# A change to a kernel

A Trainium2 kernel in Tile for eight cores. Each change is traced through the code before it is run; then its result is given, and at the end why.

## The inputs

From the reference program:

~~~python
kernel_name = 'mk_adaln_d1_jaxref_r8_bed3bb'
_drawn_inputs = setup_float32
def setup_float32(seed: int=0):
    np.random.seed(seed)
    _w = jnp.asarray
    def _L0_attn_setup():
        import math
        import jax, jax.numpy as jnp
        import numpy as np
        B, S, D, H = (2, 256, 128, 16)
        HD = D // H
        key = jax.random.key(0)
        k1, k2, k3 = jax.random.split(key, 3)
        h = jax.random.normal(k1, (B, S, D), dtype=jnp.float32)
        Wqvk = jax.random.normal(k2, (D, 3 * D), dtype=jnp.float32) * (1.0 / math.sqrt(D))
        Wo = jax.random.normal(k3, (D, D), dtype=jnp.float32) * (1.0 / math.sqrt(D))
        return {'h': h, 'Wqvk': Wqvk, 'Wo': Wo}
    _L0_attn_in = _L0_attn_setup()
    def _L0_ffn_setup():
        import jax, jax.numpy as jnp
        import numpy as np
        B, S, D = (2, 256, 128)
        E, H, K = (8, 704, 2)
        N_RESERVED = 4
        key = jax.random.key(0)
        ks = jax.random.split(key, 5)
        scale = 0.02
        x = jax.random.normal(ks[0], (B, S, D), dtype=jnp.float32)
        gate_w = jax.random.normal(ks[1], (E, D), dtype=jnp.float32) * scale
        w1 = jax.random.normal(ks[2], (E, D, H), dtype=jnp.float32) * scale
        w3 = jax.random.normal(ks[3], (E, D, H), dtype=jnp.float32) * scale
        w2 = jax.random.normal(ks[4], (E, H, D), dtype=jnp.float32) * scale
        return {'x': x, 'gate_w': gate_w, 'w1': w1, 'w2': w2, 'w3': w3}
    _L0_ffn_in = _L0_ffn_setup()
    _L0_c = _w((lambda *s: np.random.randn(*s).astype(np.float32) * 0.05)(8, 128))
    _L0_wmod = _w((lambda *s: np.random.randn(*s).astype(np.float32) * 0.05)(128, 6 * 128) * 128 ** (-0.5))
    _d = {'L0_attn_h': _L0_attn_in['h'], 'L0_attn_Wqvk': _L0_attn_in['Wqvk'], 'L0_attn_Wo': _L0_attn_in['Wo'], 'L0_ffn_gate_w': _L0_ffn_in['gate_w'], 'L0_ffn_w1': _L0_ffn_in['w1'], 'L0_ffn_w2': _L0_ffn_in['w2'], 'L0_ffn_w3': _L0_ffn_in['w3'], 'L0_c': _L0_c, 'L0_wmod': _L0_wmod}
    _x0 = _d['L0_attn_h']
    _d['L0_attn_h'] = jax.random.normal(jax.random.fold_in(jax.random.key(0), 1), (8, 256, 128), dtype=_x0.dtype)
    del _x0
    return _d
def setup_float32(seed=0):
    import zlib
    import numpy as np
    out = dict(_drawn_inputs(seed))
    spreads = {}
    factors = {'L0_ffn_gate_w': 8.0, 'L0_ffn_w1': 8.0, 'L0_ffn_w2': 8.0, 'L0_ffn_w3': 8.0}
    for name, (base, spread) in spreads.items():
        noise = np.random.default_rng([zlib.crc32(name.encode()), seed]).standard_normal(out[name].shape)
        drawn = base * np.exp(spread * noise) if base else spread * noise
        out[name] = jnp.asarray(drawn.astype(out[name].dtype))
    for name, factor in factors.items():
        out[name] = (out[name] * factor).astype(out[name].dtype)
    return out
def setup_inputs():
    return {k: jnp.asarray(v).astype(jnp.bfloat16) for k, v in setup_float32(0).items()}
~~~

## The kernel

This version passes the check below.

~~~python
from contextlib import ExitStack
import numpy as np
from concourse import mybir, bass
CORES = ("core_a", "core_b", "hbm")
BF = mybir.dt.bfloat16
F32 = mybir.dt.float32
ALU = mybir.AluOpType
ACTF = mybir.ActivationFunctionType
X = mybir.AxisListType.X
E, H, NCH = 4, 704, 22
SCALE = 128.0 ** -0.5
def input_shard_spec():
    return {"L0_attn_h": (CORES, None, None), "L0_c": (CORES, None)}
def bc(ap, axis, n):
    ap = ap.unsqueeze(axis)
    shape = list(ap.shape)
    shape[axis] = n
    return ap.to_broadcast(shape)
def kernel(tc, ins, outs):
    nc = tc.nc
    out = outs[0]
    x, Wqvk, Wo = ins["L0_attn_h"], ins["L0_attn_Wqvk"], ins["L0_attn_Wo"]
    gw, w1, w2, w3 = ins["L0_ffn_gate_w"], ins["L0_ffn_w1"], ins["L0_ffn_w2"], ins["L0_ffn_w3"]
    c, wmod = ins["L0_c"], ins["L0_wmod"]
    V, S, G, T = nc.vector, nc.scalar, nc.gpsimd, nc.tensor
    with tc.sbuf_pool(name="sb", bufs=1) as sb, tc.psum_pool(name="ps", bufs=1) as ps, ExitStack() as ctx:
        _n = [0]
        ps2 = [None]
        ctx1 = ctx.enter_context(ExitStack())
        ctx2 = ctx.enter_context(ExitStack())
        def t_(shape, dt=BF, name=None):
            return sb.tile(shape, dt, name=name)
        def tmp(shape, dt=F32):
            _n[0] += 1
            return sb.tile(shape, dt, name=f"tmp{_n[0]}")
        def p_(tag, shape, dt=F32, pool=None):
            _n[0] += 1
            pool = ps if tag in ("sA", "sB") else ps2[0]
            if pool is None:
                pool = ps2[0] = ctx2.enter_context(tc.psum_pool(name="ps2", bufs=1))
            return pool.tile(shape, dt, name=f"ps{_n[0]}", tag=tag, bufs=1)
        xs = t_([128, 2, 128], BF, "xs")
        ccol = t_([128, 1], BF, "ccol")
        wm = t_([128, 768], BF, "wm")
        wq = t_([128, 384], BF, "wq")
        wo = t_([128, 128], BF, "wo")
        gwb = t_([128, 4], BF, "gwb")
        w1s = t_([128, E, H], BF, "w1s")
        w3s = t_([128, E, H], BF, "w3s")
        w2s = t_([128, NCH, 128], BF, "w2s")
        every = [t_([128, 8, 128], BF, f"every{i}") for i in range(2)]
        idb = t_([128, 128], BF, "idb")
        idf = tmp([128, 128])
        msk = t_([128, 128], BF, "msk")
        wqm = t_([128, 4, 128], BF, "wqm")
        vaug = t_([128, 2, 16, 9], BF, "vaug")
        half = tmp([128, 1])
        w2g = t_([128, NCH + 2, 128], BF, "w2g")
        w1f = w1s[:].rearrange("p e h -> p (e h)")
        w3f = w3s[:].rearrange("p e h -> p (e h)")
        ET = mybir.EngineType
        with tc.manual_schedule(engines={ET.PE, ET.DVE, ET.Activation, ET.Pool, ET.SP}), \
                tc.collective(replica_groups=[list(range(8))], shared_outs=[every[0][:], every[1][:]], sems=2) as cc:
            nc.sync.dma_start(out=xs[:], in_=x[0].rearrange("(t p) d -> p t d", p=128))
            nc.scalar.dma_start(out=ccol[:], in_=c.rearrange("o d -> d o"))
            nc.sync.dma_start(out=wm[:], in_=wmod[:, :])
            nc.sync.dma_start(out=wq[:], in_=Wqvk[:, :])
            nc.sync.dma_start(out=w1s[:], in_=w1[0:4].rearrange("e d h -> d e h"))
            nc.sync.dma_start(out=w3s[:], in_=w3[0:4].rearrange("e d h -> d e h"))
            nc.sync.dma_start(out=wo[:], in_=Wo[:, :])
            nc.sync.dma_start(out=gwb[:], in_=gw[0:4, :].rearrange("e d -> d e"))
            w2v = w2[0:4].rearrange("e h d -> (e h) d").rearrange("(c p) d -> p c d", p=128)
            nc.sync.dma_start(out=w2s[:, 0:11, :], in_=w2v[:, 0:11, :])
            nc.sync.dma_start(out=w2s[:, 11:22, :], in_=w2v[:, 11:22, :])
            S.preload_act_table_set("exp_and_others")
            zt = t_([128, 512], BF, "zt")
            V.memset(zt[:], 0.0)
            V.memset(idb[:], 1.0)
            V.memset(msk[:], 0.0)
            V.memset(half[:], -0.5)
            sts = [tmp([128, 9]) for _ in range(4)]
            for st in sts:
                V.memset(st[:, 6:8], 0.0)
                V.memset(st[:, 8:9], 128 * 1e-5)
            for e in range(E):
                V.memset(w2g[0:64, 6 * e, :] if e % 2 else w2g[64:128, 6 * e + 5, :], 0.0)
            V.memset(wqm[:], 0.0)
            V.memset(vaug[:, :, :, 8:9], 1.0)
            G.affine_select(idb[:], idb[:], [[1, 128]], ALU.is_equal, 0.0, base=0, channel_multiplier=-1)
            G.affine_select(msk[:], msk[:], [[1, 128]], ALU.is_ge, -1.0e30, base=0, channel_multiplier=-1)
            G.tensor_copy(idf[:], idb[:])
            def ln_stats(k, src):
                mv, rs = tmp([128, 2]), tmp([128, 1])
                V.bn_stats(sts[k][:, 0:6], src)
                V.bn_aggr(mv[:], sts[k][:])
                G.tensor_tensor(rs[:], mv[:, 1:2], half[:], ALU.pow)
                return mv, rs
            def premask(s_p):
                for gg in range(2):
                    T.matmul(s_p[:, gg, :], lhsT=idb[:], rhs=bc(msk[:], 1, 4), start=True, stop=False)
            def warm(ap, n=1):
                for _ in range(n):
                    T.matmul(ap, lhsT=zt[:, 0:128], rhs=zt[:], start=True, stop=True)
            sA, sB = p_("sA", [128, 2, 512]), p_("sB", [128, 2, 512])
            warm(sA[:, 0, :], 3)
            premask(sA)
            premask(sB)
            ps1 = ctx1.enter_context(tc.psum_pool(name="ps1", bufs=1))
            def b_(k, shape, dt=F32):
                _n[0] += 1
                return ps1.tile(shape, dt, name=f"b{_n[0]}", tag=f"b{k}", bufs=1)
            ln1 = [None, None]
            ln1[0] = ln_stats(0, xs[:, 0, :])
            th, sc = tmp([128, 1]), tmp([128, 1])
            S.activation(th[:], ccol[:], ACTF.Tanh, scale=0.5)
            V.scalar_tensor_tensor(sc[:], th[:], 1.0, ccol[:], ALU.add, ALU.mult)
            s3 = t_([128, 3], BF, "s3")
            r1, r2 = tmp([128, 1]), tmp([128, 1])
            st1, mv1, rs1 = sts[1], tmp([128, 2]), tmp([128, 1])
            V.bn_stats(st1[:, 0:6], xs[:, 1, :])
            V.tensor_copy(s3[:, 0:1], sc[:])
            V.bn_aggr(mv1[:], st1[:])
            V.tensor_tensor(r1[:], sc[:], s3[:, 0:1], ALU.subtract)
            G.tensor_tensor(rs1[:], mv1[:, 1:2], half[:], ALU.pow)
            ln1[1] = (mv1, rs1)
            mcol_p = b_(1, [128, 4])
            wrm = b_(4, [128, 512])
            for k, j in enumerate((1, 4, 0, 3)):
                T.matmul(mcol_p[:, k:k + 1], lhsT=wm[:, j * 128:(j + 1) * 128], rhs=s3[:, 0:1], start=True, stop=True)
            for j in range(4):
                S.copy(wqm[:].rearrange("p j (g jj e) -> p j g jj e", g=4, jj=4)[:, j, :, j, :],
                       wq[:, 0:128].rearrange("p (g jj e) -> p g jj e", g=4, jj=4)[:, :, j, :])
            mcol = tmp([128, 4])
            CA, CB, SA, SB = (mcol[:, k:k + 1] for k in range(4))
            hT, kT, qm, xns, hps = [], [], [], [], []
            for i in range(2):
                xns.append(t_([128, 128], BF, f"xn{i}"))
                hps.append(b_(2 + i, [128, 128], BF))
                hT.append(t_([128, 128], BF, f"hT{i}"))
                qm.append(t_([128, 4, 128], BF, f"qm{i}"))
                kT.append(t_([128, 128], BF, f"kT{i}"))
            def xnorm(i):
                mv, rs = ln1[i]
                V.tensor_scalar(xns[i][:], xs[:, i, :], mv[:, 0:1], rs[:], ALU.subtract, ALU.mult)
                T.transpose(hps[i][:], xns[i][:], idb[:])
            warm(wrm[:], 1)
            xnorm(0)
            warm(wrm[:], 1)
            V.tensor_scalar(mcol[:, 0:2], mcol_p[:, 0:2], 0.5, 1.0, ALU.mult, ALU.add)
            V.tensor_scalar(mcol[:, 2:4], mcol_p[:, 2:4], 0.5, None, ALU.mult)
            V.tensor_copy(s3[:, 1:2], r1[:])
            xnorm(1)
            V.tensor_tensor(r2[:], r1[:], s3[:, 1:2], ALU.subtract)
            V.tensor_scalar(hT[0][:], hps[0][:], CA, SA, ALU.mult, ALU.add)
            S.activation(hT[1][:], hps[1][:], ACTF.Identity, scale=CA, bias=SA)
            V.tensor_copy(s3[:, 2:3], r2[:])
            k0 = b_(1, [128, 128])
            T.matmul(k0[:], lhsT=wq[:, 256:384], rhs=hT[0][:], start=True, stop=True)
            qa = b_(2, [128, 256])
            for j in range(2):
                T.matmul(qa[:, j * 128:(j + 1) * 128], lhsT=wqm[:, j, :], rhs=hT[0][:], start=True, stop=True)
            qb = b_(3, [128, 256])
            for j in range(2):
                T.matmul(qb[:, j * 128:(j + 1) * 128], lhsT=wqm[:, j + 2, :], rhs=hT[0][:], start=True, stop=True)
            k1 = b_(1, [128, 128])
            T.matmul(k1[:], lhsT=wq[:, 256:384], rhs=hT[1][:], start=True, stop=True)
            v0 = b_(4, [128, 128])
            T.matmul(v0[:], lhsT=hT[0][:], rhs=wq[:, 128:256], start=True, stop=True)
            S.copy(kT[0][:], k0[:])
            V.tensor_copy(qm[0][:, 0:2, :].rearrange("p j s -> p (j s)"), qa[:])
            S.copy(qm[0][:, 2:4, :].rearrange("p j s -> p (j s)"), qb[:])
            q1 = b_(2, [128, 512])
            for j in range(4):
                T.matmul(q1[:, j * 128:(j + 1) * 128], lhsT=wqm[:, j, :], rhs=hT[1][:], start=True, stop=True)
            V.tensor_copy(kT[1][:], k1[:])
            V.tensor_copy(qm[1][:].rearrange("p j s -> p (j s)"), q1[:])
            V.tensor_copy(vaug[:, 0, :, 0:8], v0[:].rearrange("p (h e) -> p h e", e=8))
            P = {}
            def score_mm(s_p, i, tt, gp, masked):
                for gg in range(2):
                    g = 2 * gp + gg
                    T.matmul(s_p[:, gg, :], lhsT=kT[tt][32 * g:32 * g + 32, :],
                             rhs=qm[i][32 * g:32 * g + 32].rearrange("p j s -> p (j s)"), start=not masked, stop=True)
            def expo(s_p, i, tt, gp):
                pt = t_([128, 8, 128], BF, f"P{i}{tt}{gp}")
                S.activation(pt[:].rearrange("p h s -> p (h s)"), s_p[:].rearrange("p a b -> p (a b)"), ACTF.Exp, scale=SCALE)
                P[(i, tt, gp)] = pt
            def av(o_p, i, gp):
                tts = [0] if i == 0 else [1, 0]
                for k in range(8):
                    h = 8 * gp + k
                    for n, tt in enumerate(tts):
                        T.matmul(o_p[:, h, :], lhsT=P[(i, tt, gp)][:, k, :], rhs=vaug[:, tt, h, :],
                                 start=(n == 0), stop=(n == len(tts) - 1))
            rds, flags = {}, {}
            ons, oTs, x2, lns, xn2s, h2, h2f, cws = {}, {}, {}, {}, {}, {}, {}, {}
            def normalize(i, o_p):
                on = t_([128, 16, 8], BF, f"on{i}")
                rd = tmp([128, 16])
                V.reciprocal(rd[:], o_p[:, :, 8])
                rds[i] = rd
                V.tensor_tensor(on[:], o_p[:, :, 0:8], bc(rd[:], 2, 8), ALU.mult)
                ons[i] = on
            def mid_t(i):
                oT_p = p_("m", [128, 128], BF)
                T.transpose(oT_p[:], ons[i][:].rearrange("p h e -> p (h e)"), idb[:])
                oT = t_([128, 128], BF, f"oT{i}")
                V.tensor_copy(oT[:], oT_p[:])
                oTs[i] = oT
            def mid_wo(i):
                wo_p = p_("m", [128, 128])
                T.matmul(wo_p[:], lhsT=oTs[i][:], rhs=wog[:], start=True, stop=True)
                x2[i] = tmp([128, 128])
                V.tensor_tensor(x2[i][:], wo_p[:], xs[:, i, :], ALU.add)
            def mid_ln(i):
                lns[i] = ln_stats(2 + i, x2[i][:])
            def mid_xn(i):
                mv, rs = lns[i]
                xn2s[i] = tmp([128, 128])
                V.tensor_scalar(xn2s[i][:], x2[i][:], mv[:, 0:1], rs[:], ALU.subtract, ALU.mult)
            def mid_h(i):
                hp = p_("m", [128, 128])
                T.transpose(hp[:], xn2s[i][:], idf[:])
                h2[i] = t_([128, 128], BF, f"h2{i}")
                V.tensor_scalar(h2[i][:], hp[:], CB, SB, ALU.mult, ALU.add)
                h2f[i] = tmp([128, 128])
                S.activation(h2f[i][:], hp[:], ACTF.Identity, scale=CB, bias=SB)
            gst = {}
            def gate(i, stage):
                if stage == 0:
                    lg_p = p_("m", [128, 4])
                    T.matmul(lg_p[:], lhsT=h2f[i][:], rhs=gwT[:], start=True, stop=True)
                    lg = lgs[i]
                    V.tensor_copy(lg[:, 0:4], lg_p[:])
                    gst[i] = [tmp([128, 8]), tmp([128, 1]), tmp([128, 4]), tmp([128, 4]), tmp([128, 4])]
                    cws[i] = tmp([128, 4])
                    return
                m8, hs, dl, th_, mk = gst[i]
                lg = lgs[i]
                if stage == 1:
                    V.max(m8[:], lg[:])
                elif stage == 2:
                    V.tensor_tensor(hs[:], m8[:, 0:1], m8[:, 1:2], ALU.add)
                    V.tensor_scalar(mk[:], lg[:, 0:4], m8[:, 1:2], 0.5, ALU.is_ge, ALU.mult)
                elif stage == 5:
                    S.activation(th_[:], dl[:], ACTF.Tanh, scale=0.5)
                elif stage == 3:
                    V.scalar_tensor_tensor(dl[:], lg[:, 0:4], 2.0, hs[:].to_broadcast([128, 4]), ALU.mult, ALU.subtract)
                elif stage == 4:
                    V.scalar_tensor_tensor(cws[i][:], th_[:], 1.0, mk[:], ALU.add, ALU.mult)
            def check(i):
                rd, top, ne, bad = rds[i], tmp([128, 16]), tmp([128, 16]), tmp([128, 1])
                V.tensor_scalar(top[:], rd[:], 1.0e30, None, ALU.min)
                V.scalar_tensor_tensor(ne[:], rd[:], 1.0e-30, top[:], ALU.max, ALU.not_equal, accum_out=bad[:])
                cnt = p_("m", [1, 1])
                T.matmul(cnt[:], lhsT=bad[:], rhs=onef[:], start=True, stop=True)
                fi = t_([1, 1], mybir.dt.int32, f"flag{i}")
                V.tensor_scalar(fi[:], cnt[:], 0.5, None, ALU.is_gt)
                flags[i] = fi
            def exact(i):
                T_, nh = 128 * (i + 1), 4 // (i + 1)
                oall = tmp([128, 16, 9])
                S.preload_act_table_set("exp_and_others")
                for h0 in range(0, 16, nh):
                    g = h0 // 4
                    s_p = p_("o", [128, nh, T_])
                    for k in range(nh):
                        j = (h0 + k) % 4
                        for tt in range(i + 1):
                            dst = s_p[:, k, tt * 128:(tt + 1) * 128]
                            if tt == i:
                                T.matmul(dst, lhsT=msk[:], rhs=idb[:], start=True, stop=False)
                            T.matmul(dst, lhsT=qm[i][32 * g:32 * g + 32, j, :], rhs=kT[tt][32 * g:32 * g + 32, :],
                                     start=tt != i, stop=True)
                    nm = sb.tile([128, nh], F32, name=f"nm{i}{h0}", tag=f"nm{i}", bufs=1)
                    V.tensor_reduce(nm[:], s_p[:], axis=X, op=ALU.max, negate=True)
                    V.tensor_scalar(nm[:], nm[:], SCALE, None, ALU.mult)
                    pn = sb.tile([128, nh, T_], BF, name=f"pn{i}{h0}", tag=f"pn{i}", bufs=1)
                    for k in range(nh):
                        S.activation(pn[:, k, :], s_p[:, k, :], ACTF.Exp, bias=nm[:, k:k + 1], scale=SCALE)
                    pT_p = p_("m", [128, nh, T_], BF)
                    for k in range(nh):
                        for tt in range(i + 1):
                            T.transpose(pT_p[:, k, tt * 128:(tt + 1) * 128], pn[:, k, tt * 128:(tt + 1) * 128], idb[:])
                    pT = sb.tile([128, nh, T_], BF, name=f"pT{i}{h0}", tag=f"pT{i}", bufs=1)
                    V.tensor_copy(pT[:], pT_p[:])
                    ov = p_("m", [128, nh, 9])
                    for k in range(nh):
                        for tt in range(i + 1):
                            T.matmul(ov[:, k, :], lhsT=pT[:, k, tt * 128:(tt + 1) * 128], rhs=vaug[:, tt, h0 + k, :],
                                     start=tt == 0, stop=tt == i)
                    V.tensor_copy(oall[:, h0:h0 + nh, :], ov[:])
                S.preload_act_table_set("silu_and_others")
                rd = tmp([128, 16])
                V.reciprocal(rd[:], oall[:, :, 8])
                on = t_([128, 16, 8], BF, f"onx{i}")
                V.tensor_tensor(on[:], oall[:, :, 0:8], bc(rd[:], 2, 8), ALU.mult)
                oT_p = p_("m", [128, 128], BF)
                T.transpose(oT_p[:], on[:].rearrange("p h e -> p (h e)"), idb[:])
                oT = t_([128, 128], BF, f"oTx{i}")
                V.tensor_copy(oT[:], oT_p[:])
                wo_p = p_("m", [128, 128])
                T.matmul(wo_p[:], lhsT=oT[:], rhs=wog[:], start=True, stop=True)
                x2x = tmp([128, 128])
                V.tensor_tensor(x2x[:], wo_p[:], xs[:, i, :], ALU.add)
                mv, rs = ln_stats(2 + i, x2x[:])
                xn = tmp([128, 128])
                V.tensor_scalar(xn[:], x2x[:], mv[:, 0:1], rs[:], ALU.subtract, ALU.mult)
                hp = p_("m", [128, 128])
                T.transpose(hp[:], xn[:], idf[:])
                hb, hf = t_([128, 128], BF, f"h2x{i}"), tmp([128, 128])
                V.tensor_scalar(hb[:], hp[:], CB, SB, ALU.mult, ALU.add)
                V.tensor_scalar(hf[:], hp[:], CB, SB, ALU.mult, ALU.add)
                lg_p = p_("m", [128, 4])
                T.matmul(lg_p[:], lhsT=hf[:], rhs=gwT[:], start=True, stop=True)
                lg, m8, hs, dl, th_, mk, cw = lgs[i], tmp([128, 8]), tmp([128, 1]), tmp([128, 4]), tmp([128, 4]), tmp([128, 4]), tmp([128, 4])
                V.tensor_copy(lg[:, 0:4], lg_p[:])
                V.max(m8[:], lg[:])
                V.tensor_tensor(hs[:], m8[:, 0:1], m8[:, 1:2], ALU.add)
                V.tensor_scalar(mk[:], lg[:, 0:4], m8[:, 1:2], 0.5, ALU.is_ge, ALU.mult)
                V.scalar_tensor_tensor(dl[:], lg[:, 0:4], 2.0, hs[:].to_broadcast([128, 4]), ALU.mult, ALU.subtract)
                S.activation(th_[:], dl[:], ACTF.Tanh, scale=0.5)
                V.scalar_tensor_tensor(cw[:], th_[:], 1.0, mk[:], ALU.add, ALU.mult)
                y = None
                for q in range(0, NCH, 2):
                    ab_p = p_("o", [128, 2, 256])
                    for wsel, wf in enumerate((w1f, w3f)):
                        for k in range(2):
                            T.matmul(ab_p[:, wsel, k * 128:(k + 1) * 128], lhsT=wf[:, (q + k) * 128:(q + k + 1) * 128], rhs=hb[:],
                                     start=True, stop=True)
                    sl = sb.tile([128, 256], BF, name=f"slx{i}{q}", tag=f"slx{i}", bufs=1)
                    hh = sb.tile([128, 2, 128], BF, name=f"hhx{i}{q}", tag=f"hhx{i}", bufs=1)
                    S.activation(sl[:], ab_p[:, 0, :], ACTF.Silu)
                    V.tensor_tensor(hh[:].rearrange("p a b -> p (a b)"), sl[:], ab_p[:, 1, :], ALU.mult)
                    for k in range(2):
                        for sl_ in SLOTS[q + k]:
                            e = sl_ // 6
                            if sl_ % 6 == 0:
                                y = p_("m", [128, 128])
                            T.matmul(y[:], lhsT=hh[:, k, :], rhs=w2g[:, sl_, :], start=(sl_ % 6 == 0), stop=(sl_ % 6 == 5))
                            if sl_ % 6 == 5:
                                V.scalar_tensor_tensor(acc[i][:] if e == 3 else x2x[:], y[:], cw[:, e:e + 1], x2x[:], ALU.mult, ALU.add)
            def guard(i):
                fl = nc.values_load(flags[i][0:1, 0:1], engines=[ET.PE, ET.DVE, ET.Activation, ET.Pool], min_val=0, max_val=1)
                with tc.If(fl == 1):
                    exact(i)
            def w2scale(es):
                for e in es:
                    c0, odd = (11 * e + 1) // 2, e % 2
                    if odd:
                        G.tensor_tensor(w2g[64:128, 6 * e, :], w2s[64:128, c0 - 1, :], gB[64:128, 1, :], ALU.mult)
                    G.tensor_tensor(w2g[:, 6 * e + odd:6 * e + odd + 5, :], w2s[:, c0:c0 + 5, :], bc(gB[:, 1, :], 1, 5), ALU.mult)
                    if not odd:
                        G.tensor_tensor(w2g[0:64, 6 * e + 5, :], w2s[0:64, c0 + 5, :], gB[0:64, 1, :], ALU.mult)
            SLOTS = {}
            for ch in range(NCH):
                SLOTS[ch] = [ch] if ch < 5 else [5, 6] if ch == 5 else [ch + 1] if ch < 16 else [17, 18] if ch == 16 else [ch + 2]
            GR = [list(range(q0, min(q0 + 4, NCH))) for q0 in range(0, NCH, 4)]
            abp, hhs, acc, ypt = {}, {}, {}, {}
            YB = {0: "ooom", 1: "omom"}
            def ab_mm(i, q):
                ab_p = p_("s" + "ABC"[(6 * i + q) % 3], [128, 2, 512])
                for wsel, wf in enumerate((w1f, w3f)):
                    for k, ch in enumerate(GR[q]):
                        T.matmul(ab_p[:, wsel, k * 128:(k + 1) * 128], lhsT=wf[:, ch * 128:(ch + 1) * 128], rhs=h2[i][:],
                                 start=True, stop=True)
                abp[(i, q)] = ab_p
            sls = {}
            def silu(i, q):
                n = len(GR[q])
                sls[(i, q)] = sb.tile([128, 512], BF, name=f"sl{i}{q}", tag="sl", bufs=4)
                S.activation(sls[(i, q)][:, 0:n * 128], abp[(i, q)][:, 0, 0:n * 128], ACTF.Silu)
            def glu(i, q):
                n = len(GR[q])
                ab_p = abp[(i, q)]
                sl = sls[(i, q)]
                hh = sb.tile([128, 4, 128], BF, name=f"hh{i}{q}", tag="hh", bufs=4)
                V.tensor_tensor(hh[:].rearrange("p a b -> p (a b)")[:, 0:n * 128], sl[:, 0:n * 128], ab_p[:, 1, 0:n * 128], ALU.mult)
                hhs[(i, q)] = hh
            YS = {0: {0: ("o", 3), 18: ("m", 1)}, 1: {0: ("o", 2), 12: ("m", 1), 18: ("o", 1)}}
            def y_mm(i, q):
                if q == 0:
                    acc[i] = x2[i]
                for k, ch in enumerate(GR[q]):
                    for sl_ in SLOTS[ch]:
                        e = sl_ // 6
                        if sl_ in YS[i]:
                            tag, n = YS[i][sl_]
                            yt = p_(tag, [128, n, 128])
                            for j in range(n):
                                ypt[(i, e + j)] = yt[:, j, :]
                        T.matmul(ypt[(i, e)], lhsT=hhs[(i, q)][:, k, :], rhs=w2g[:, sl_, :],
                                 start=(sl_ % 6 == 0), stop=(sl_ % 6 == 5))
            def combine(i, e):
                nacc = tmp([128, 128]) if e < 3 else t_([128, 128], BF, f"mine{i}")
                V.scalar_tensor_tensor(nacc[:], ypt[(i, e)], cws[i][:, e:e + 1], acc[i][:], ALU.mult, ALU.add)
                acc[i] = nacc
            def send(i):
                inc = cc.remote_dma_broadcast_einops(every[i][:], acc[i][:], remote_sem=cc.sems[i], repeat="R (q e) f -> S (R q) e f", sizes={"e": 8})
                cc.wait_inc(cc.sems[i], inc, acquire=[every[i][:]])
                nc.sync.dma_start(out=out[:, i * 128:(i + 1) * 128, :].rearrange("r (q e) d -> r q (e d)", e=8), in_=every[i][:].rearrange("p e f -> p (e f)"))
            score_mm(sA, 0, 0, 0, True)
            expo(sA, 0, 0, 0)
            score_mm(sB, 0, 0, 1, True)
            expo(sB, 0, 0, 1)
            gB_p = b_(1, [128, 2, 128])
            for k in range(3):
                T.matmul(gB_p[:], lhsT=s3[:, k:k + 1].to_broadcast([128, 128]),
                         rhs=wm[:].rearrange("p (a b d) -> p a b d", a=2, b=3)[:, :, 2, :],
                         start=(k == 0), stop=(k == 2))
            v1 = b_(4, [128, 128])
            T.matmul(v1[:], lhsT=hT[1][:], rhs=wq[:, 128:256], start=True, stop=True)
            sg, ab, gB = tmp([128, 2, 128]), tmp([128, 2, 128]), tmp([128, 2, 128])
            V.tensor_scalar(sg[:], gB_p[:], 0.0, 0.5, ALU.is_ge, ALU.subtract)
            V.tensor_copy(vaug[:, 1, :, 0:8], v1[:].rearrange("p (h e) -> p h e", e=8))
            V.scalar_tensor_tensor(ab[:], gB_p[:], 2.0, sg[:], ALU.mult, ALU.mult)
            V.scalar_tensor_tensor(gB[:], ab[:], 0.5, sg[:], ALU.max, ALU.mult)
            gwT = tmp([128, 4])
            onef = tmp([128, 1])
            G.memset(onef[:], 1.0)
            wog = t_([128, 128], BF, "wog")
            G.tensor_tensor(wog[:], wo[:], gB[:, 0, :], ALU.mult)
            G.tensor_copy(gwT[:], gwb[:])
            lgs = [tmp([128, 8]), tmp([128, 8])]
            for i in range(2):
                G.memset(lgs[i][:, 4:8], -3.0e38)
            ctx1.close()
            o0 = p_("o", [128, 16, 9])
            m0 = p_("m", [128, 512])
            sC = p_("sC", [128, 2, 512])
            premask(sC)
            score_mm(sC, 1, 1, 0, True)
            expo(sC, 1, 1, 0)
            sA2 = p_("sA", [128, 2, 512])
            score_mm(sA2, 1, 0, 0, False)
            expo(sA2, 1, 0, 0)
            av(o0, 0, 0)
            av(o0, 0, 1)
            warm(m0[:], 2)
            normalize(0, o0)
            sB2 = p_("sB", [128, 2, 512])
            premask(sB2)
            score_mm(sB2, 1, 1, 1, True)
            expo(sB2, 1, 1, 1)
            mid_t(0)
            sC2 = p_("sC", [128, 2, 512])
            score_mm(sC2, 1, 0, 1, False)
            expo(sC2, 1, 0, 1)
            S.preload_act_table_set("silu_and_others")
            mid_wo(0)
            wA = p_("sA", [128, 2, 512])
            warm(wA[:, 0, :], 2)
            mid_ln(0)
            o1 = p_("o", [128, 16, 9])
            av(o1, 1, 0)
            warm(wA[:, 0, :], 3)
            mid_xn(0)
            w2scale([0])
            mid_h(0)
            av(o1, 1, 1)
            normalize(1, o1)
            ab_mm(0, 0)
            silu(0, 0)
            mid_t(1)
            ab_mm(0, 1)
            silu(0, 1)
            mid_wo(1)
            glu(0, 0)
            gate(0, 0)
            ab_mm(0, 2)
            silu(0, 2)
            w2scale([1])
            mid_ln(1)
            gate(0, 1)
            glu(0, 1)
            gate(0, 2)
            check(0)
            y_mm(0, 0)
            ab_mm(0, 3)
            mid_xn(1)
            gate(0, 3)
            silu(0, 3)
            gate(0, 5)
            glu(0, 2)
            mid_h(1)
            y_mm(0, 1)
            ab_mm(0, 4)
            gate(0, 4)
            silu(0, 4)
            w2scale([2, 3])
            glu(0, 3)
            gate(1, 0)
            y_mm(0, 2)
            ab_mm(0, 5)
            silu(0, 5)
            gate(1, 1)
            glu(0, 4)
            gate(1, 2)
            check(1)
            y_mm(0, 3)
            ab_mm(1, 0)
            silu(1, 0)
            combine(0, 0)
            glu(0, 5)
            gate(1, 3)
            y_mm(0, 4)
            ab_mm(1, 1)
            silu(1, 1)
            gate(1, 5)
            combine(0, 1)
            glu(1, 0)
            gate(1, 4)
            y_mm(0, 5)
            ab_mm(1, 2)
            silu(1, 2)
            combine(0, 2)
            glu(1, 1)
            combine(0, 3)
            guard(0)
            send(0)
            for q in range(6):
                if q + 3 < 6:
                    ab_mm(1, q + 3)
                    silu(1, q + 3)
                y_mm(1, q)
                if q + 2 < 6:
                    glu(1, q + 2)
                if q == 2:
                    combine(1, 0)
                if q == 3:
                    combine(1, 1)
            combine(1, 2)
            combine(1, 3)
            guard(1)
            send(1)
~~~

## The check

Each version is built for the chip and then run in the instruction-level simulator with its race detector on. The run must end, and the outputs must be finite and agree with the reference within bounds. A version can fail by a data race, a semaphore race, a deadlock, NaN or inf, wrong values, a read of memory that it has not written, or a refusal by the build. The simulator fills memory that was never written with NaN and refuses most reads of bytes that still belong to an earlier tile. Tile gives a tile its slot at its first write; tiles of one tag take their slots in the order in which the code first writes them, while other ready work may be reordered; a deadlock over slots is found when the kernel is built. The race detector takes semaphore waits and drains, with what follows from them, as order. Queue order serves between TensorE's matmuls and transposes, except in the row-tile case below; on another engine it does not order a compute instruction's write after an earlier compute instruction's read, whatever the distance. It also counts as data races, when nothing orders them, two engines on one PSUM bank and 32-partition quadrant, reads included; two matmuls from different row tiles of one tiling mode into one bank and quadrant; and two Pool instructions in which different Q7 cores both read or both write the same 16 partitions, the cores being counted from each operand's start partition. A wait on an engine's compute instruction covers its earlier compute instructions. Most reads of SBUF or PSUM bytes last written under another tensor's name are refused, padding included.

## Change 1, to the kernel above

~~~diff
--- before.py
+++ after.py
@@ -248,15 +248,18 @@
                     V.scalar_tensor_tensor(dl[:], lg[:, 0:4], 2.0, hs[:].to_broadcast([128, 4]), ALU.mult, ALU.subtract)
                 elif stage == 4:
                     V.scalar_tensor_tensor(cws[i][:], th_[:], 1.0, mk[:], ALU.add, ALU.mult)
+            bads = {}
             def check(i):
                 rd, top, ne, bad = rds[i], tmp([128, 16]), tmp([128, 16]), tmp([128, 1])
                 V.tensor_scalar(top[:], rd[:], 1.0e30, None, ALU.min)
                 V.scalar_tensor_tensor(ne[:], rd[:], 1.0e-30, top[:], ALU.max, ALU.not_equal, accum_out=bad[:])
+                bads[i] = bad
+            def load_flag():
                 cnt = p_("m", [1, 1])
-                T.matmul(cnt[:], lhsT=bad[:], rhs=onef[:], start=True, stop=True)
-                fi = t_([1, 1], mybir.dt.int32, f"flag{i}")
-                V.tensor_scalar(fi[:], cnt[:], 0.5, None, ALU.is_gt)
-                flags[i] = fi
+                for i in range(2):
+                    T.matmul(cnt[:], lhsT=bads[i][:], rhs=onef[:], start=i == 0, stop=i == 1)
+                V.tensor_scalar(flag[:], cnt[:], 0.5, None, ALU.is_gt)
+                return nc.values_load(flag[0:1, 0:1], engines=[ET.PE, ET.DVE, ET.Activation, ET.Pool], min_val=0, max_val=1)
             def exact(i):
                 T_, nh = 128 * (i + 1), 4 // (i + 1)
                 oall = tmp([128, 16, 9])
@@ -340,10 +343,6 @@
                             T.matmul(y[:], lhsT=hh[:, k, :], rhs=w2g[:, sl_, :], start=(sl_ % 6 == 0), stop=(sl_ % 6 == 5))
                             if sl_ % 6 == 5:
                                 V.scalar_tensor_tensor(acc[i][:] if e == 3 else x2x[:], y[:], cw[:, e:e + 1], x2x[:], ALU.mult, ALU.add)
-            def guard(i):
-                fl = nc.values_load(flags[i][0:1, 0:1], engines=[ET.PE, ET.DVE, ET.Activation, ET.Pool], min_val=0, max_val=1)
-                with tc.If(fl == 1):
-                    exact(i)
             def w2scale(es):
                 for e in es:
                     c0, odd = (11 * e + 1) // 2, e % 2
@@ -417,6 +416,7 @@
             V.scalar_tensor_tensor(gB[:], ab[:], 0.5, sg[:], ALU.max, ALU.mult)
             gwT = tmp([128, 4])
             onef = tmp([128, 1])
+            flag = t_([1, 1], mybir.dt.int32, "flag")
             G.memset(onef[:], 1.0)
             wog = t_([128, 128], BF, "wog")
             G.tensor_tensor(wog[:], wo[:], gB[:, 0, :], ALU.mult)
@@ -516,8 +516,6 @@
             combine(0, 2)
             glu(1, 1)
             combine(0, 3)
-            guard(0)
-            send(0)
             for q in range(6):
                 if q + 3 < 6:
                     ab_mm(1, q + 3)
@@ -527,9 +525,13 @@
                     glu(1, q + 2)
                 if q == 2:
                     combine(1, 0)
+                    fl = load_flag()
                 if q == 3:
                     combine(1, 1)
             combine(1, 2)
             combine(1, 3)
-            guard(1)
+            with tc.If(fl == 0):
+                exact(0)
+                exact(1)
+            send(0)
             send(1)
~~~

### Trace

1. The hunks, in order.
 - `bads = {}` and `check(i)`: the count matmul, the per-half `flag{i}` tile and its compare leave; `bads[i] = bad` stays behind. One use of PSUM tag "m" per half goes away.
 - `load_flag()`: one new tile `cnt = p_("m", [1, 1])`, two matmuls into it, a compare into `flag`, a `values_load` for four engines.
 - `guard` is removed.
 - `flag` is a new [1, 1] int32 SBUF tile beside `onef`.
 - `guard(0)` and `send(0)` leave the place before the last loop.
 - In the loop, `fl = load_flag()` follows `combine(1, 0)` at q == 2. At the end one `tc.If(fl == 0)` holds `exact(0)` and `exact(1)`, then both sends.

2. `check`. `bad` comes from `accum_out=bad[:]`, once per half. `check(0)` and `check(1)` both stand before the last loop, so `bads[0]` and `bads[1]` exist when `load_flag` is called, and each has its own tmp name, so no other tile is put under that name. The later read merely keeps 4 bytes per partition alive longer. This closes.

3. Operands of `load_flag`. Both matmuls take a [128, 1] F32 stationary operand and `onef` (F32, filled by `G.memset(onef[:], 1.0)`). The output is one PSUM element on one partition. `start=i == 0, stop=i == 1` makes one group: the first clears and overwrites, the second adds, as the Trainium skill states for PSUM accumulation. The sum is the number of bad entries of both halves. `V.tensor_scalar(flag[:], cnt[:], 0.5, None, ALU.is_gt)` reads PSUM on VectorE and writes a 4-byte SBUF element, which is legal. `flag` is written there before `values_load` reads it. Nothing wrong with the operands.

4. Sense of the condition. `flag` is 1 where the count exceeds 0.5. The old branch was `fl == 1`; the new one is `fl == 0`. With ordinary finite denominators `rd` lies between 1e-30 and 1e30, `top` equals `rd`, `ne` is 0 and `flag` is 0. The exact path would therefore run on ordinary inputs. Does that give wrong values? `exact` recomputes softmax with the row maximum subtracted, then the same projection, normalization, gate and experts, and writes `acc[i][:]` at e == 3. The result should agree with the fast path up to rounding. So the inversion alone points at extra work, not at a wrong answer.

5. Slots of tag "m" around the new tile. Each tile of tag "m" is made with `bufs=1`, so there is one slot. The loop must be run by hand. `YS[1]` is `{0: ("o", 2), 12: ("m", 1), 18: ("o", 1)}`. Slot numbers come from SLOTS: ch 0-4 give 0-4, ch 5 gives 5 and 6, ch 6-15 give 7-16, ch 16 gives 17 and 18, ch 17-21 give 19-23. GR groups are 0-3, 4-7, 8-11, 12-15, 16-19, 20-21.
 - q = 0: slots 0-3, tag "o" tile for experts 0 and 1.
 - q = 1: ch 4-7, slots 4, 5, 6, 7, 8; expert 0 ends at slot 5.
 - q = 2: ch 8-11, slots 9, 10, 11, 12. Slot 12 is in `YS[1]`, so a new "m" tile is made for expert 2 and first written here, with start=True.
 - q = 3: ch 12-15, slots 13-16, still that "m" tile.
 - q = 4: ch 16-19, slots 17, 18, 19, 20, 21. Slot 17 has 17 % 6 == 5 and ends expert 2; slot 18 opens an "o" tile.
 - q = 5: slots 22 and 23.

6. Where does `cnt` fall? At q == 2 the order is `y_mm(1, q)`, then `glu(1, 4)`, then `combine(1, 0)`, then `load_flag()`. So `cnt` is a "m" tile whose first write comes after the first write of expert 2's "m" tile (slot 12). Its matmul needs the one slot, which expert 2's tile holds until its last accessor is done. That last accessor is `combine(1, 2)`, whose instruction reads `ypt[(1, 2)]`. It is traced after the loop.

7. Can `combine(1, 2)` run before the `cnt` matmul? It reads expert 2's finished sum, which needs slots 13-16 of `y_mm(1, 3)` and slot 17 of `y_mm(1, 4)`. These are TensorE matmuls written after the `cnt` matmul. The block stands under `tc.manual_schedule(engines={ET.PE, ET.DVE, ET.Activation, ET.Pool, ET.SP})`, which names TensorE and VectorE, so their order is the written one. The cycle is then: `cnt` matmul waits for release of the "m" tile; the release waits for `combine(1, 2)` on VectorE; that waits for the slot 13-17 matmuls; those stand behind the `cnt` matmul in the TensorE queue. VectorE closes a second cycle: the compare reading `cnt` is written before `combine(1, 2)` and waits for the `cnt` matmul.

8. Could the cycle be escaped by reordering? Only if the scheduler moved the `cnt` matmuls and the compare behind `combine(1, 2)`, against the written order on two manually scheduled engines. The surrounding code agrees with written order: `combine(1, 1)` stands at q == 3 exactly so that the two-expert "o" tile is released before slot 18 needs "o" in `y_mm(1, 4)`. The former placements of the count agree too: `check(0)` and `check(1)` preceded slot 18 of half 0 in `y_mm(0, 4)`, where "m" is next held for an expert, and that one is released by `combine(0, 3)` before the last loop. The suspicion does not close; it is a deadlock over slots.

9. Remaining places, briefly. Inside `exact`, each "m" tile is consumed before the next: `pT_p` is copied to `pT`, `ov` to `oall`, and each `y` is read at sl_ % 6 == 5 before the next expert's tile is made, also at ch 5 and ch 16 where two slots meet. The "o" tiles `s_p` and `ab_p` are likewise read before replacement. By then `combine(1, 3)` has released "o" and `combine(1, 2)` has released "m".

10. Row tiles in `exact`. All heads of one `s_p` lie in one group: h0 steps by 4 or 2, so g is constant over k. Between groups VectorE and ScalarE read the tile before it is replaced. Accumulation groups in one bank are closed one after another, so a later start clears only bits of finished columns. No further fault appears.

11. Sends. `acc[0]` is `mine0` after `combine(0, 3)`, and `exact(0)` writes the same tile; moving `send(0)` after the branch keeps it reading a written tile. Each send uses its own `cc.sems[i]`, and the order 0 then 1 stays. No fault found here.

12. Weighing. The inverted condition would run a path that seems numerically equivalent. The slot cycle of steps 6 and 7 is independent of data and arises while the kernel is being scheduled, before any output exists. The forecast is that the build finds a deadlock over the single "m" slot, with the `cnt` matmul waiting on expert 2's accumulator of half 1.

Verdict before the run: it deadlocks (chance of passing: 5 in 100).

### Result

The version deadlocked.

~~~text
concourse.bass_interp.DeadlockException: Deadlock detected!
Tile ps103_665 (needed by I-666, InstMatmult from kernel.py::260) is waiting for a slot of tag 'm' of pool 'ps2' (bufs=1); all of that tag's slots are held by ps101_659.
If the tiles on a line above must be live at the same time, raise bufs= for their tag or give some of them another tag.
Core 0, ins I-667, InstMatmult from kernel.py::260 deadlocked waiting for instruction I-666, InstMatmult from kernel.py::260 to start in instruction I-667
Core 0, ins I-668, InstTensorScalarPtr from kernel.py::261 deadlocked waiting for instruction I-667, InstMatmult from kernel.py::260 to complete in instruction I-668
Core 0, ins I-670, InstTensorLoad from kernel.py::262 deadlocked waiting for instruction I-668, InstTensorScalarPtr from kernel.py::261 to complete in instruction I-670
Core 0, ins I-671, InstTensorLoad from kernel.py::262 deadlocked waiting for instruction I-668, InstTensorScalarPtr from kernel.py::261 to complete in instruction I-671
Core 0, ins I-672, InstTensorLoad from kernel.py::262 deadlocked waiting for instruction I-667, InstMatmult from kernel.py::260 to start in instruction I-672
Core 0, ins I-676, InstRegisterAlu from kernel.py::262 deadlocked waiting for instruction I-672, InstTensorLoad from kernel.py::262 to start in instruction I-676
Core 0, ins I-678, InstRegisterAlu from kernel.py::262 deadlocked waiting for instruction I-672, InstTensorLoad from kernel.py::262 to start in instruction I-678
Core 0, ins I-678, InstRegisterAlu from kernel.py::262 deadlocked waiti
~~~

## Trying a fix

Steps 6 and 7 found it: `ps103_665` is `cnt`, `ps101_659` expert 2's "m" tile, and I-666 the first count matmul. The count must run before slot 12, so q == 1 serves. Step 4's inverted `fl == 0` would leave bad denominators unrepaired and is mended too.

~~~diff
--- before.py
+++ after.py
@@ -524,12 +524,13 @@
                 if q + 2 < 6:
                     glu(1, q + 2)
+                if q == 1:
+                    fl = load_flag()
                 if q == 2:
                     combine(1, 0)
-                    fl = load_flag()
                 if q == 3:
                     combine(1, 1)
             combine(1, 2)
             combine(1, 3)
-            with tc.If(fl == 0):
+            with tc.If(fl == 1):
                 exact(0)
                 exact(1)
~~~

At q == 1 the previous "m" holder is half 0's expert 3, whose last reader `combine(0, 3)` is already written. The compare frees `cnt` before slot 12 needs "m" in `y_mm(1, 2)`. The loads wait only for earlier work. The remaining risk is the longer-lived register value and a fault around the joined branch or the moved `send(0)` that the deadlock hid; neither shows in the code, so a pass is likely. Chance of passing: 88 in 100.

The patched version passed the check.

The pass confirms that the slot cycle is gone at q == 1, though not on a chip. The patch cures the fault and keeps one count and one branch; the four flag loads wait one trip earlier. "The count must run before slot 12" is too strong: after `combine(1, 2)` the "m" slot is free too. No run tested the return to `fl == 1` alone, so that hunk is not proven by the pass.

## Why change 1 failed

A tile of a one-slot tag waits, at its first write, for the last reader of the tile before it. If that reader needs work queued behind the write on a manually scheduled engine, the slot never frees. This comes from the check's text on slots and from the message; the way back through `combine(1, 2)` comes from the code. Before the change, each half's count was read into its flag before an expert's "m" tile was opened.

On a chip. The build stops while the instructions are being ordered, so no program exists and nothing reaches a chip.

The trace in hindsight. The forecast was right. Steps 5 to 7 decided it and hold: the hand run of the slots puts slot 12 ahead of `cnt`. Step 3's "number of bad entries" rests on a guess, since no line of the kernel says what `accum_out` accumulates. Step 4 weighs the inverted test on ordinary inputs only; with a bad denominator, `fl == 0` would skip the repair. The patched version tests `fl == 1`, so by step 4's arithmetic ordinary inputs skip the exact path, and its run bears little on what step 10 says of `exact`. The build does bear on step 9: both `exact` calls were built inside the branch, and no deadlock over their slots was found.

To carry over. When a change adds or moves a tile of a tag with few slots, or a tile's last reader, list that tag's first writes in code order. For each first write that needs a held slot, check that the last reader of the tile holding it does not depend on work queued behind that write on a manually scheduled engine.
